# A change to a kernel

A Trainium2 kernel in raw Bass. Each change is traced through the code before it is run; then its result is given, and at the end why.

## The inputs

From the reference program:

~~~python
kernel_name = 'mk_flamingo_gated_d2_seqx_r4_4bfe82'
~~~

The reference program's inputs, by name, type and shape:

~~~text
x: float32 [4, 1024, 256]
ctx_1024: float32 [4, 77, 256]
mask_BxS2_bf0: bool [4, 77]
g_xattn: float32 [2]
g_ffn: float32 [2]
L0_xattn_Wq_c: float32 [256, 256]
L0_xattn_bq_c: float32 [256]
L0_xattn_Wk_s: float32 [256, 256]
L0_xattn_bk_s: float32 [256]
L0_xattn_Wv_s: float32 [256, 256]
L0_xattn_bv_s: float32 [256]
L0_xattn_Wq_s: float32 [256, 256]
L0_xattn_bq_s: float32 [256]
L0_xattn_Wk_c: float32 [256, 256]
L0_xattn_bk_c: float32 [256]
L0_xattn_Wv_c: float32 [256, 256]
L0_xattn_bv_c: float32 [256]
L0_xattn_Wg: float32 [256, 512]
L0_xattn_bg: float32 [256]
L0_ffn_Wr: float32 [256, 8]
L0_ffn_Wi: float32 [8, 256, 256]
L0_ffn_Wo: float32 [8, 256, 256]
L1_xattn_W: float32 [256, 256]
L1_xattn_b: float32 [256]
L1_ffn_w1_w: float32 [1024, 256]
L1_ffn_w1_s: float32 [1024]
L1_ffn_w2_w: float32 [1024, 256]
L1_ffn_w2_s: float32 [1024]
L1_ffn_h1_w: float32 [1024, 1024]
L1_ffn_h1_s: float32 [1024]
L1_ffn_h2_w: float32 [1024, 1024]
L1_ffn_h2_s: float32 [1024]
L1_ffn_w3_w: float32 [256, 1024]
L1_ffn_w3_s: float32 [256]
~~~

## The kernel

This version passes the check below. Parts that the changes do not touch are left out, as marked.

~~~python
from contextlib import ExitStack
import numpy as np
import concourse.bass as bass
from concourse import mybir
F32 = mybir.dt.float32
F32R = mybir.dt.float32r
BF16 = mybir.dt.bfloat16
I32 = mybir.dt.int32
U8 = mybir.dt.uint8
U16 = mybir.dt.uint16
ALU = mybir.AluOpType
ACT = mybir.ActivationFunctionType
X = mybir.AxisListType.X
P = 128
B, S, D, L = 4, 1024, 256, 77
KC = D // P
JT = S // P
NT = B * JT
G = 4
NG = NT // G
GN = G * P
# ... lines 22 to 24 left out
BL = B * L
# ... lines 26 to 35 left out
CHUNK = 4
NCK = [-(-n // CHUNK) for n in EB]
# ... lines 38 to 49 left out
SCALE = float(D) ** -0.5
# ... lines 51 to 56 left out
def program(nc, d):
    ctx = ExitStack()
    with ctx:
# ... lines 60 to 62 left out
        cursor = {k: v[0] for k, v in room.items()}
        bytes_of = {U8: 1, U16: 2, BF16: 2}
        def place(region, name, shape, dt=F32, at=None):
            size = int(np.prod(shape[1:])) * bytes_of.get(dt, 4)
            size = -(-size // 32) * 32
            start = cursor[region] if at is None else at
            assert start + size <= room[region][1], (name, start + size)
            cursor[region] = start + size
            return nc.alloc_sbuf_tensor_at(name, shape, dt, offset=base + start)
        def sem(name):
            return ctx.enter_context(nc.semaphore(name))
        x = place("x", "x_residual", [P, NT, D])
        ident = place("small", "identity", [P, P])
# ... lines 76 to 84 left out
        gh = place("small", "gate_half", [P, 1])
# ... lines 86 to 90 left out
        onec = place("small", "ones_column", [P, 1])
# ... lines 92 to 104 left out
        KT = place("weights", "keys_T", [P, KC, BL], at=cursor["weights"] - B * 2 * D * 4)
        QT = place("weights", "queries_T", [P, KC, BL])
        VVh = place("weights", "values_and_gate_high", [L, B, 2 * D], F32R,
# ... lines 108 to 114 stand in the diff
        ri1 = place("weights", "inv_sum", [P, JT])
# ... lines 116 to 122 stand in the diff
        ub = place("weights", "update_of_sub2char", [P, 2, D])
        P1Tl = place("weights", "probs_T_low", [L, S], F32R)
        P1Th = place("weights", "probs_T_high", [L, S], F32R, at=wo_at)
# ... lines 126 to 160 left out
        kept = cursor["weights"]
# ... lines 162 to 165 left out
        kept = cursor["weights"]
        vv = place("weights", "slot_or_none", [P, JM, E], at=M2_at + 4 * E * 4)
        cursor["weights"] = kept
        kept = cursor["weights"]
# ... lines 170 to 173 left out
        kept = cursor["weights"]
        qi = place("weights", "slot_tile_and_chunk", [P, 2, JM, 2], I32, at=rk_at)
        cursor["weights"] = kept
        kept = cursor["weights"]
        qf = place("weights", "slot_tile_and_chunk_value", [P, 2, JM, 2], at=rk_at + 2 * JM * 2 * 4)
        cursor["weights"] = kept
        kept = cursor["weights"]
        row4 = place("weights", "slot_row", [P, JM, 2], at=rmarked_at + 4 * EM * E + 160)
        cursor["weights"] = kept
        kept = cursor["weights"]
# ... lines 184 to 186 left out
        tq = place("weights", "tiles_integer", [P, E], I32)
        t1 = place("weights", "tiles", [P, 4 + E])
        t2 = place("weights", "tiles_of_two", [P, 4 + E])
        t4 = place("weights", "tiles_of_four", [P, 4 + E])
        t8 = place("weights", "tiles_so_far", [P, 4 + E])
        sbase = place("weights", "slot_base", [P, E])
        kept = cursor["weights"]
        e24 = place("weights", "tile_past_expert", [1, EM, E], at=rmarked_at)
        cursor["weights"] = kept
        kept = cursor["weights"]
        esum = place("weights", "tile_experts_past", [1, EM], at=rmarked_at + 4 * EM * E)
# ... lines 198 to 208 left out
        ctxT = place("work", "context_T", [P, KC, BL])
        E1 = place("work", "probs", [P, JT, L], at=cursor["work"] - KC * BL * 4)
# ... lines 211 to 221 stand in the diff
        xnT = place("work", "x_normalised_T", [P, KC, S])
        vf_at = cursor["work"]
# ... lines 224 to 240 stand in the diff
        marked = place("work", "marked", [P, G, 2 * E])
# ... lines 242 to 280 left out
        w1t = place("work", "context_weight", [P, KC, D])
# ... lines 282 to 284 left out
        ps = ctx.enter_context(nc.psum_tensor("psum", [P, 8, 512], F32))
# ... lines 286 to 303 left out
        proj_v = sem("projection_saved_by_vector")
# ... lines 305 to 311 stand in the diff
        vl_r = sem("values_low_ready")
# ... lines 313 to 317 left out
        stats_1 = sem("ln_stats_1_ready")
        inv_1 = sem("ln_rstd_1_ready")
        stats = sem("ln_stats_ready")
        inv = sem("ln_rstd_ready")
        xn_r = sem("x_normalised_ready")
# ... lines 323 to 338 stand in the diff
        p1l_v = sem("probs_T_low_saved")
        t2_v = sem("pooled_T_saved")
# ... lines 341 to 415 left out
        def col(name, m):
            return cols[:, COLS.index(name), m:m + 1]
# ... lines 418 to 423 left out
        class Steps:
            def __init__(self, eng, s):
                self.eng, self.s, self.start, self.n = eng, s, 0, 0
            def mark(self, ins):
                ins.then_inc(self.s, 1)
                self.n += 1
            def wait(self, back=0):
                self.eng.wait_ge(self.s, self.start + self.n - back)
            def link(self, ins):
                self.mark(ins)
                self.wait()
# ... lines 435 to 437 left out
            def leave(self, passes):
                assert self.n == self.per, (self.n, self.per)
# ... lines 440 to 445 stand in the diff
            return g == 0 and j < 2
# ... lines 447 to 517 left out
        def _(sp):
# ... lines 519 to 535 left out
            for i in range(NS):
                dst = slots[i].rearrange("(c p j) d -> p c (j d)", c=NCK[i], j=CHUNK)
# ... lines 538 to 570 left out
        def _(pe):
            mm = pe.matmul
# ... lines 573 to 576 left out
            def project(w, bank):
                for m in range(KC):
                    for k in range(KC):
                        last = mm(ps[:, bank + m, 0:BL], w[:, k, m * P:(m + 1) * P], ctxT[:, k, :],
                                  start=(k == 0), stop=(k == KC - 1))
                    last.then_inc(proj, 1)
            def score_map(w, src, bank):
                for m in range(KC):
                    for k in range(KC):
                        last = mm(ps[:, bank + m, 0:BL], wa(w)[:, k, m * P:(m + 1) * P], src[:, k, :],
# ... lines 587 to 599 stand in the diff
                if b == 0:
# ... lines 601 to 603 left out
                bank = 2 + b % 2
                for half, (src, w) in enumerate(((ctxT, "Wv_sT"), (VT, "WgT0"))):
                    o = ps[0:L, bank, half * D:(half + 1) * D]
# ... lines 607 to 619 left out
            def expert(e):
                if e == 0:
                    pe.wait_ge(exp_in, 32)
                    pe.wait_ge(val_v, 2 * B)
                if e == 2:
                    pe.wait_ge(fw_v, 2)
                if e >= 4:
                    pe.wait_ge(ex_l, e - 3)
                for m in range(KC):
                    for k in range(KC):
                        last = mm(ps[:, (e + 2) % 4, m * D:(m + 1) * D], wi[:, k, e, m * P:(m + 1) * P],
                                  wo[:, k, e, :], start=(k == 0), stop=(k == KC - 1))
                last.then_inc(ex_ps, 1)
            def a_turn(c, tiles):
                for j in tiles:
# ... lines 635 to 637 left out
                    elif c == 0:
                        pe.wait_ge(map_v, 2)
# ... lines 640 to 687 stand in the diff
                                  start=(k == 0), stop=(k == KC - 1))
# ... lines 689 to 697 left out
            def a_sum(b, j):
                if j == 0:
                    pe.wait_ge(vh_r, B)
                    pe.wait_ge(vl_r, B)
                    pe.wait_ge(p1t_v, 2 * b + 2)
                    pe.wait_ge(p1l_v, 2 * b + 2)
                    pe.wait_ge(sh_r, b + 1)
                    pe.wait_ge(sl_r, b + 1)
                n = b * JT + j
                if b == B - 1:
                    pe.wait_ge(ua_r, n)
                    pe.wait_ge(ub_r, n)
                elif n >= 2:
                    pe.wait_ge(ua_r, n - 1)
                    pe.wait_ge(ub_r, n - 1)
                t = slice(j * P, (j + 1) * P)
                first, second = sum_banks(b, j)
                mm(ps[:, first, :], P1Th[0:L, t], VVh[0:L, b, :], start=True, stop=False)
                mm(ps[:, first, :], P1Th[0:L, t], VVl[0:L, b, :], start=False, stop=False)
                mm(ps[:, first, :], P1Tl[0:L, t], VVh[0:L, b, :], start=False, stop=False)
                mm(ps[:, first, D:2 * D], IT[0:L, t], SSh[0:L, b % 2, D:2 * D], start=False, stop=False)
                mm(ps[:, first, D:2 * D], IT[0:L, t], SSl[0:L, b % 2, D:2 * D], start=False, stop=True)
                mm(ps[:, second, 0:D], IT[0:L, t], SSh[0:L, b % 2, 0:D], start=True, stop=False)
                mm(ps[:, second, 0:D], IT[0:L, t], SSl[0:L, b % 2, 0:D], start=False, stop=True).then_inc(fin, 1)
# ... lines 722 to 771 left out
            project(wa("Wq_sT"), 2)
            pe.wait_ge(aw2_in, 16)
            pe.wait_ge(proj_v, 2)
            score_map("Wq_c", KT, 4)
            pe.wait_ge(proj_v, 4)
            score_map("Wk_c", QT, 0)
            pe.wait_ge(cols_in, N_COLS)
# ... lines 779 to 802 stand in the diff
# ... lines 803 to 806 left out
# ... lines 807 to 823 stand in the diff
                    b_turn(0, 0, (0, 1))
# ... lines 825 to 836 stand in the diff
# ... lines 837 to 1121 left out
        def _(act):
            for first, end, done in ((0, 1, aw0_in), (1, 2, aw1_in), (2, 4, aw2_in), (4, len(AW), aw3_in)):
                act.dma_start(aw[:, first:end], d["aw"][:, first:end]).then_inc(done, 16)
            act.dma_start(w1t[:], d["w1T"]).then_inc(aw3_in, 16)
# ... lines 1126 to 1128 left out
            def context_projected():
                for m in range(KC):
                    act.wait_ge(proj, 7 + m)
                    act.activation(ypT[:, m, :], ps[:, m, 0:BL], ACT.Relu, bias=col("b1", m)).then_inc(proj_s, 1)
            def values_high(b):
                act.wait_ge(val_v, 2 * b + 2)
                act.activation(VVh[0:L, b, :], vf[:, b % 2, :], ACT.Copy).then_inc(vh_r, 1)
            def expert(e):
                act.wait_ge(ex_ps, e + 1)
                act.activation(wexp_h[:, :, e * D:(e + 1) * D],
                               ps[:, (e + 2) % 4, :].rearrange("p (m c) -> p m c", m=KC), ACT.Copy).then_inc(ex_h, 1)
            def a_turn(c, tiles):
                for j in tiles:
                    act.wait_ge(tp, c * JT + (j + 1))
                    act.activation(xnT[:, :, j * P:(j + 1) * P],
# ... lines 1144 to 1164 stand in the diff
                    act.activation(E1[:, j, :], E1[:, j, :], ACT.Copy, scale=ri1[:, j:j + 1]).then_inc(e1n, 1)
            def a_probs_T(c):
                for q in range(2):
                    act.wait_ge(p1t_ps, 2 * c + (q + 1))
# ... lines 1169 to 1175 stand in the diff
                if c >= 2:
                    act.wait_ge(fin, (c - 1) * JT)
                act.activation(SSh[0:L, c % 2, :], SSf[0:L, :], ACT.Copy).then_inc(sh_r, 1)
            def a_sum(b, j):
                n = b * JT + j
                act.wait_ge(fin, n + 1)
                if n >= 2:
                    act.wait_ge(ua_r, n - 1)
                    act.wait_ge(ub_r, n - 1)
                act.activation(th[:, j % 2, :], ps[:, sum_banks(b, j)[0], D:2 * D], ACT.Tanh, scale=0.5).then_inc(th_r, 1)
            def b_high(g, s, tiles):
                for j in tiles:
                    act.wait_ge(tp, NT + 1 + j + G * g)
                    act.activation(xTh[:, s, :, j * P:(j + 1) * P],
                                   ps[:, turn_bank(g, j), 0:D].rearrange("p (k c) -> p k c", k=KC), ACT.Copy
                                   ).then_inc(xh_r, 1)
            def b_logits(g):
                act.wait_ge(rt_ps, g + 1)
                act.activation(lgT[:], ps[0:E, route_bank(g), :], ACT.Copy).then_inc(rt_s, 1)
            def b_exp(g):
                act.wait_ge(lg_r, g + 1)
# ... lines 1197 to 1210 stand in the diff
                expert(e)
            a_normalise_probs(0, 0)
            a_normalise_probs(0, 1)
            act.wait_ge(it_in, 16)
            act.activation(IT[:], IT_f[:], ACT.Copy).then_inc(it_r, 1)
            for e in range(5, E):
                expert(e)
# ... lines 1218 to 1220 left out
            a_turn(1, (6, 7))
# ... lines 1222 to 1240 stand in the diff
                    b_high(0, 0, (0, 1))
# ... lines 1242 to 1254 stand in the diff
                a_probs_T(c)
            b_logits(0)
            b_exp(0)
            def examine(slices):
                for i in slices:
# ... lines 1260 to 1266 left out
                    act.activation(dump[:], low.rearrange("p n o -> p (n o)"), ACT.Copy,
                                   accum_out=lowsum[:, i:i + 1]).then_inc(ck_r, 1)
                    act.wait_ge(ck_r, i + 1)
            def c_turn(c):
                for pair in range(2):
                    act.wait_ge(tpc, 1 + pair + 2 * c)
                    act.activation(xcT_h[:, :, 2 * pair * P:(2 * pair + 2) * P],
                                   ps[:, pair, :].rearrange("p (k c) -> p k c", k=KC), ACT.Copy).then_inc(xTc_r, 1)
            def c_project(c):
                for m in range(KC):
                    act.wait_ge(xp_ps, 2 * c + m + 1)
                    act.activation(xpT[:, m, :], ps[:, 2 + m, :], ACT.Relu, bias=col("b1", m)).then_inc(xp_r, 1)
# ... lines 1279 to 1282 left out
            def c_exp(c):
                act.wait_ge(mc_r, c + 1)
                for j in range(G):
                    act.activation(EC[:, j, :], ps[:, 3, j * L:(j + 1) * L], ACT.Exp, bias=nmc[:, j:j + 1],
                                   scale=1.0).then_inc(ec_r, 1)
# ... lines 1288 to 1323 left out
            def stage_d(short):
                def turn(n):
                    for pair in range(2):
                        act.wait_ge(tp, XT0 + 1 + pair + 2 * n)
                        dst, done = (xdT_h, xh_r) if short else (xdT_f, xT_r)
# ... lines 1329 to 1331 left out
                def r_turn(s, p):
                    bank = 6 + p % 2 if p < 4 else 4 + p % 2
# ... lines 1334 to 1368 left out
                def group(n, b):
# ... lines 1370 to 1379 left out
                    for layer, (full, part) in enumerate(((hb_f, hb_h), (ha_f, ha_h))):
                        for c in range(HC):
                            q = 2 * HC * n + HC * layer + c + 1
                            act.wait_ge(d2_ps, q)
                            act.activation(full[:, c, :], ps[:, 6 + c % 2, :], ACT.Gelu,
                                           scale=sc1[:, 2 + layer, c:c + 1]).then_inc(g_r, 1)
# ... lines 1386 to 1425 left out
        def _(dve):
# ... lines 1427 to 1447 left out
            dve.memset(onec[:], 1.0).then_inc(const_ready, 1)
# ... lines 1449 to 1464 left out
            def kept_context():
# ... lines 1466 to 1468 left out
                for b in range(B):
                    st.mark(dve.tensor_scalar(yk[0:L, b, 0:D], ctxr[:, b, :], keep[:, b:b + 1], gt[0:L, 1:2],
                                              ALU.mult, ALU.mult))
                    st.mark(dve.tensor_copy(yk[0:L, b, D:D + 1], keep[:, b:b + 1]))
            def batch_stats(b, half):
                dve.wait_ge(x_in[b], 16)
# ... lines 1475 to 1498 stand in the diff
                    dve.wait_ge(vl_r, b - 1)
                dve.scalar_tensor_tensor(vf[:, b % 2, 0:D], ps[0:L, 2 + b % 2, 0:D], gh[0:L, 0:1], row("bv_s"),
                                         ALU.mult, ALU.add).then_inc(val_v, 1)
                dve.tensor_tensor(vf[:, b % 2, D:2 * D], ps[0:L, 2 + b % 2, D:2 * D], row("bg"), ALU.add
# ... lines 1503 to 1511 left out
            def expert(e):
                dve.wait_ge(ex_h, e + 1)
                dve.tensor_tensor(wexp_l[:, :, e * D:(e + 1) * D],
                                  ps[:, (e + 2) % 4, :].rearrange("p (m c) -> p m c", m=KC),
                                  wexp_h[:, :, e * D:(e + 1) * D].bitcast(F32), ALU.subtract).then_inc(ex_l, 1)
            def a_start(c, tiles):
                if tiles[0] == 0:
                    dve.wait_ge(inv_1, c + 1)
                    if c:
# ... lines 1521 to 1546 stand in the diff
                                         ALU.mult, ALU.add).then_inc(sf_v, 1)
                dve.scalar_tensor_tensor(SSf[0:L, D:2 * D], ps[0:L, 7, D:2 * D], rs2[:, 3:4], bvg[:],
                                         ALU.mult, ALU.add).then_inc(sf_v, 1)
            def a_probs_T(c):
                for q in range(2):
                    dve.wait_ge(p1t_v, 2 * c + (q + 1))
                    t = slice(q * GN, (q + 1) * GN)
                    dve.tensor_tensor(P1Tl[0:L, t], ps[0:L, 4 + q, :], P1Th[0:L, t].bitcast(F32), ALU.subtract
                                      ).then_inc(p1l_v, 1)
# ... lines 1556 to 1559 left out
            def a_sum(b, j):
                q, n = j % 2, b * JT + j
                first, second = sum_banks(b, j)
                dve.wait_ge(th_r, n + 1)
                if n >= 2:
                    wait_alone(xupd, n - 1)
                dve.scalar_tensor_tensor(ua[:, q, :], th[:, q, :], 1.0, ps[:, first, 0:D], ALU.add, ALU.mult
                                         ).then_inc(ua_r, 1)
                dve.scalar_tensor_tensor(ub[:, q, :], th[:, q, :], 1.0, ps[:, second, 0:D], ALU.subtract, ALU.mult
                                         ).then_inc(ub_r, 1)
            def a_measure(b, tiles):
                for i in tiles:
                    wait_alone(xupd, b * JT + i + 1)
                    measure(b * JT + i, G + i % G)
                    if i % G == G - 1:
                        aggregate(b * JT + i + 1 - G, G, G, stats)
# ... lines 1576 to 1579 left out
            def b_low(g, s, tiles):
                for j in tiles:
                    dve.wait_ge(xh_r, G * g + j + 1)
                    t = slice(j * P, (j + 1) * P)
                    dve.tensor_tensor(xTl[:, s, :, t], ps[:, turn_bank(g, j), 0:D].rearrange("p (k c) -> p k c", k=KC),
                                      xTh[:, s, :, t].bitcast(F32), ALU.subtract).then_inc(xT_r, 1)
            def b_route(g, s):
# ... lines 1587 to 1591 left out
                st.wait()
# ... lines 1593 to 1605 left out
            projected(1, QT, "bq_s", 2)
# ... lines 1607 to 1611 left out
# ... lines 1612 to 1628 stand in the diff
            expert(0)
            batch_stats(1, 0)
            expert(1)
# ... lines 1632 to 1639 stand in the diff
            for e in range(5, E):
                expert(e)
# ... lines 1642 to 1648 left out
            st.link(dve.tensor_tensor(wrl[:], wr[:], wrh[:].bitcast(F32), ALU.subtract))
# ... lines 1650 to 1687 stand in the diff
                    b_low(0, 0, (2, 3))
                a_measure(c - 1, (4,))
                a_sum(c - 1, 7)
                if c < B - 1:
                    a_measure(c - 1, (5,))
# ... lines 1693 to 1695 left out
            def b_add(g, s, m):
                for h in range(2):
                    for i in (2 * m, 2 * m + 1):
# ... lines 1699 to 1703 left out
                        else:
                            st.wait(back=1 - i % 2)
                        ins = dve.scalar_tensor_tensor(of(x, G * g + j), ps[:, 4 + i % 4, h * D:(h + 1) * D],
# ... lines 1707 to 1737 left out
            def c_max(c):
                dve.wait_ge(sb_ps, c + 1)
                dve.tensor_reduce(nmc[:], ps[:, 3, 0:G * L].rearrange("p (j c) -> p j c", j=G), X, ALU.max,
                                  negate=True).then_inc(mc_r, 1)
# ... lines 1742 to 2010 left out
                            if step.get("tiles") == t:
# ... lines 2012 to 2039 left out
        def _(pool):
            st = Steps(pool, pstep)
            def invert(t0, n, n_stats, ready=stats, done=inv):
                pool.wait_ge(ready, n_stats)
                v = mv[:, bass.ds(t0, n), 1:2].rearrange("p t o -> p (t o)")
                st.link(pool.tensor_tensor(veps[:, bass.ds(t0, n)], v, eps_t[:, 0:n], ALU.add))
                pool.tensor_tensor(rstd[:, bass.ds(t0, n)], veps[:, bass.ds(t0, n)], half_t[:, 0:n], ALU.pow
                                   ).then_inc(done, 1)
            pool.wait_ge(const_ready, 4)
# ... lines 2049 to 2058 stand in the diff
                    pool.wait_ge(ub_r, b * JT + (j + 1))
                    pool.tensor_tensor(xt, xt, ub[:, j % 2, :], ALU.subtract).then_inc(xupd, 1)
                    if j == 2 and b == B - 1:
# ... lines 2062 to 2069 stand in the diff
                    pool.wait_ge(d1_ps, HC * n + 2 * piece + 2)
                elif piece < 20:
# ... lines 2072 to 2099 left out
            def add(n):
# ... lines 2101 to 2163 left out
        last = w3.reshape(P, 2, HC // 2, D).transpose(1, 0, 2, 3)
# ... lines 2165 to 2167 left out
    weights = {"Wk_sT": a[pre + "Wk_s"].T, "Wq_sT": a[pre + "Wq_s"].T, "Wv_sT": a[pre + "Wv_s"].T,
               "Wq_c": a[pre + "Wq_c"], "Wk_c": a[pre + "Wk_c"], "Wv_cT": a[pre + "Wv_c"].T, "Wv_c": a[pre + "Wv_c"],
               "WgT0": wg[:, :D].T, "WgT1": wg[:, D:].T, "W1T": a["L1_xattn_W"].T}
# ... lines 2171 to 2206 left out
~~~

## The check

Each version is built for the chip and then run in the instruction-level simulator with its race detector on. The run must end, and the outputs must be finite and agree with the reference within bounds. A version can fail by a data race, a semaphore race, a deadlock, NaN or inf, wrong values, a read of memory that it has not written, or a refusal by the build. The simulator fills memory that was never written with NaN and refuses most reads of bytes that still belong to an earlier tile. The race detector takes semaphore waits and drains, with what follows from them, as order. Queue order serves between TensorE's matmuls and transposes, except in the row-tile case below; on another engine it does not order a compute instruction's write after an earlier compute instruction's read, whatever the distance. It also counts as data races, when nothing orders them, two engines on one PSUM bank and 32-partition quadrant, reads included; two matmuls from different row tiles of one tiling mode into one bank and quadrant; and two Pool instructions in which different Q7 cores both read or both write the same 16 partitions, the cores being counted from each operand's start partition. A wait on an engine's compute instruction covers its earlier compute instructions. Most reads of SBUF or PSUM bytes last written under another tensor's name are refused, padding included.

## Change 1, to the kernel above

~~~diff
--- before.py
+++ after.py
@@ -108,7 +108,7 @@
                     at=cursor["weights"] - 2 * KC * BL * 4 + B * 2 * D * 4)
         IT = place("weights", "interpolation_T", [L, S], F32R)
         IT_f = place("weights", "interpolation_T_loaded", [L, S], at=cursor["weights"] - S * 4)
-        mx2 = place("weights", "max_back", [L, 4])
+        nm2 = place("weights", "neg_max_back", [L, 1])
         rs2 = place("weights", "sum_back", [L, 4])
         nm1 = place("weights", "neg_max", [P, JT])
         rs1 = place("weights", "sum_probs", [P, JT])
@@ -116,7 +116,6 @@
         t2T = place("weights", "pooled_T", [P, KC, L])
         rgh = place("weights", "inv_sum_back_gated", [L, 1])
         bvg = place("weights", "value_bias_gate", [L, D])
-        c1rep = place("weights", "score_bias_repeated", [2, G * L], F32R)
         oner = place("weights", "ones_rows", [2, P], F32R)
         th = place("weights", "gate_tanh", [P, 2, D], at=wi_at)
         ua = place("weights", "update_of_char2sub", [P, 2, D])
@@ -211,11 +210,9 @@
         ctxr = place("work", "context", [L, B, D])
         VT = place("work", "values_T", [P, KC, BL])
         P2T = place("work", "probs_back_T", [P, JT, L], at=cursor["work"] - KC * BL * 4)
-        A1 = place("work", "score_map", [P, KC, BL])
-        A2 = place("work", "score_map_back", [P, KC, BL])
+        A12 = place("work", "score_maps_both", [P, KC, B, 2, L])
         maskT = place("work", "mask_T", [L, B], U8)
         keep = place("work", "keep", [L, B])
-        c2 = place("work", "score_bias_back", [L, B])
         xn_at = cursor["work"]
         xn = place("work", "x_normalised", [P, JT, D])
         xt_at = cursor["work"]
@@ -224,17 +221,23 @@
         vf = place("work", "values_and_gate", [L, 2, 2 * D])
         SSf = place("work", "sub2char_and_gate", [L, 2 * D], at=cursor["work"] - 4 * D * 4)
         cursor["work"] += 2 * D * 4
-        c1f = place("work", "score_bias", [2, BL], at=cursor["work"] - 4 * D * 4)
-        c1h = place("work", "score_bias_high", [2, BL], F32R)
+        c12h = place("work", "score_biases_high", [2, 2, BL], F32R, at=cursor["work"] - 4 * D * 4)
         onef = place("work", "ones", [2, P])
-        cursor["work"] += 4 * D * 4 - 2 * 1248 - P * 4
-        P2 = place("work", "probs_back", [L, S])
+        cursor["work"] += 4 * D * 4 - 2 * 1248 + 32 - P * 4
+        back_at = cursor["work"]
+        s2b = place("work", "sum_back_of_two", [P, 2, L])
+        mx3 = place("work", "max_back_of_bank", [P, 3, L], at=back_at)
+        mxl = place("work", "max_back_of_lane", [P, L])
+        s1b = place("work", "sum_back_of_lane", [P, L])
+        c12 = place("work", "score_biases_both", [2, B, 2, L], F32R)
+        cursor["work"] = back_at + S * 4
         wr = place("work", "router", [P, KC, E])
         wrh = place("work", "router_high", [P, KC, E], F32R)
         wrl = place("work", "router_low", [P, KC, E], F32R)
         lgT = place("work", "logits_T", [E, GN])
-        c1row = place("work", "score_bias_rows", [2, BL], at=cursor["work"] - GN * 4)
-        cursor["work"] += GN * 4 - 1248
+        kept = cursor["work"]
+        c12f = place("work", "score_biases", [2, 2, BL], at=kept - GN * 4)
+        cursor["work"] = kept
         lg = place("work", "logits", [P, G, 2 * E])
         top = place("work", "top8", [P, G, E])
         want = place("work", "to_mark", [P, G, E])
@@ -305,7 +308,6 @@
         proj_s = sem("projection_saved_by_scalar")
         map_ps = sem("score_maps_in_psum")
         map_v = sem("score_maps_saved")
-        bias_r = sem("score_bias_repeated_ready")
         val_ps = sem("values_in_psum")
         val_v = sem("values_saved")
         vh_r = sem("values_high_ready")
@@ -323,16 +325,20 @@
         tp = sem("x_transposed_in_psum")
         xT_r = sem("x_transposed_saved")
         xupd = sem("x_updated")
-        s2_ps = sem("scores_back_in_psum")
-        s2_b = sem("scores_back_bias_ready")
+        mx_r = sem("max_back_of_lane_ready")
+        mt_ps = sem("max_back_T_in_psum")
+        nm2_r = sem("neg_max_back_ready")
+        mb_ps = sem("neg_max_back_rows_in_psum")
+        p2d_r = sem("scores_back_less_max_ready")
+        sb2_r = sem("sum_back_of_lane_ready")
+        rs_ps = sem("sum_back_in_psum")
+        rsr_r = sem("inv_sum_back_ready")
         p2_r = sem("probs_back_ready")
-        s1b_ps = sem("scores_in_psum")
+        s1b_ps = sem("scores_both_in_psum")
         nm_r = sem("neg_max_ready")
         e1_r = sem("probs_ready")
         ri_r = sem("inv_sum_ready")
         e1n = sem("probs_normalised")
-        p2t_ps = sem("probs_back_T_in_psum")
-        p2t_v = sem("probs_back_T_saved")
         r2_ps = sem("pooled_in_psum")
         p1t_ps = sem("probs_T_in_psum")
         p1t_v = sem("probs_T_high_saved")
@@ -440,6 +446,12 @@
                 self.start, self.n = self.first + passes * self.per, 0
         def sum_banks(b, j):
             return (2, 3) if b == B - 1 else (j % 2, 2 + j % 2)
+        BANKS = (2, 0, 1)
+        def bank_tiles(g):
+            return range(3 * g, min(3 * g + 3, JT))
+        def both(g):
+            n = len(bank_tiles(g))
+            return ps[:, 4 + g, 0:n * 2 * L].rearrange("p (j t c) -> p t j c", t=2, c=L)
         def turn_bank(g, j):
             return 4 + j % 2 if g == 0 else j % 2
         def first_turn(g, j):
@@ -587,13 +599,9 @@
                                   start=(k == 0), stop=(k == KC - 1))
                     last.then_inc(map_ps, 1)
             def score_biases():
-                for k in range(KC):
-                    last = mm(ps[0:2, 7, 0:BL], col("bq_c", k).broadcast_to([P, 2]), KT[:, k, :],
-                              start=(k == 0), stop=(k == KC - 1))
-                last.then_inc(map_ps, 1)
-                for b in range(B):
+                for n, (name, src) in enumerate((("bq_c", KT), ("bk_c", QT))):
                     for k in range(KC):
-                        last = mm(ps[0:L, 7, BL + b:BL + b + 1], QT[:, k, b * L:(b + 1) * L], col("bk_c", k),
+                        last = mm(ps[0:2, 6 + n, 0:BL], col(name, k).broadcast_to([P, 2]), src[:, k, :],
                                   start=(k == 0), stop=(k == KC - 1))
                 last.then_inc(map_ps, 1)
             def values(b):
@@ -640,48 +648,51 @@
                     else:
                         pe.wait_ge(e1_r, c * JT)
                     transposes(xn[:, j, :], 4 + j % 2, tp)
-            def a_back_scores(c):
+            def a_both_scores(c, g):
                 pe.wait_ge(xT_r, (c + 1) * JT)
                 if c == 0:
-                    pe.wait_ge(map_v, 5)
+                    pe.wait_ge(map_v, 6)
+                elif g == 2:
+                    pe.wait_ge(t2_v, c)
                 else:
+                    pe.wait_ge(p1t_v, 2 * c - 1 + g)
+                    pe.wait_ge(p1l_v, 2 * c - 1 + g)
+                tiles = bank_tiles(g)
+                n = len(tiles)
+                mm(ps[:, 4 + g, 0:n * 2 * L], oner[:],
+                   c12[:, c].rearrange("p n c -> p (n c)").unsqueeze(1).broadcast_to([2, n, 2 * L]),
+                   start=True, stop=False)
+                for i, j in enumerate(tiles):
+                    for k in range(KC):
+                        last = mm(ps[:, 4 + g, i * 2 * L:(i + 1) * 2 * L], xnT[:, k, j * P:(j + 1) * P],
+                                  A12[:, k, c].rearrange("p n c -> p (n c)"),
+                                  start=False, stop=(i == n - 1 and k == KC - 1))
+                last.then_inc(s1b_ps, 1)
+            def a_max_T(c):
+                pe.wait_ge(mx_r, c + 1)
+                if c:
                     pe.wait_ge(sf_v, 2 * c)
-                for h in range(2):
-                    for k in range(KC):
-                        last = mm(ps[0:L, 6 + h, :], A2[:, k, c * L:(c + 1) * L], xnT[:, k, h * 512:(h + 1) * 512],
-                                  start=(k == 0), stop=(k == KC - 1))
-                last.then_inc(s2_ps, 1)
-            def a_scores(c, q):
-                if q == 0:
-                    pe.wait_ge(bias_r, c + 1)
-                if c:
-                    pe.wait_ge(p1t_v, 2 * c - 1 + q)
-                    pe.wait_ge(p1l_v, 2 * c - 1 + q)
-                mm(ps[:, 4 + q, 0:G * L], oner[:], c1rep[:], start=True, stop=False)
-                for i in range(G):
-                    j = q * G + i
-                    for k in range(KC):
-                        last = mm(ps[:, 4 + q, i * L:(i + 1) * L], xnT[:, k, j * P:(j + 1) * P],
-                                  A1[:, k, c * L:(c + 1) * L], start=False, stop=(i == G - 1 and k == KC - 1))
-                last.then_inc(s1b_ps, 1)
-            def a_probs_back_T(c):
-                pe.wait_ge(p2_r, 2 * c + 2)
-                for j in range(JT):
-                    last = pe.transpose(ps[:, 6 + j // G, (j % G) * L:(j % G + 1) * L],
-                                        P2[:, j * P:(j + 1) * P], ident[0:L, 0:L])
-                    if j % G == G - 1:
-                        last.then_inc(p2t_ps, 1)
+                pe.transpose(ps[0:L, 7, 0:P], mxl[:], ident[:]).then_inc(mt_ps, 1)
+            def a_max_rows(c):
+                pe.wait_ge(nm2_r, c + 1)
+                mm(ps[:, 7, P:P + L], nm2[:].broadcast_to([L, P]), ident[0:L, 0:L], start=True, stop=True
+                   ).then_inc(mb_ps, 1)
+            def a_sum_back(c):
+                pe.wait_ge(sb2_r, c + 1)
+                mm(ps[0:L, 7, 2 * P:2 * P + 1], s1b[:], onec[:], start=True, stop=True).then_inc(rs_ps, 1)
             def a_pool(c, k):
-                for j in range(JT):
-                    if k == 0 and j % G == 0:
-                        pe.wait_ge(p2t_v, 2 * c + (j // G + 1))
-                    last = mm(ps[:, 6, k * L:(k + 1) * L], xn[:, j, k * P:(k + 1) * P], P2T[:, j, :],
-                              start=(j == 0), stop=(j == JT - 1))
+                for i, g in enumerate(BANKS):
+                    if k == 0:
+                        pe.wait_ge(p2_r, 3 * c + i + 1)
+                    for j in bank_tiles(g):
+                        last = mm(ps[:, 6, (4 + k) * L:(5 + k) * L], xn[:, j, k * P:(k + 1) * P], P2T[:, j, :],
+                                  start=(j == 6), stop=(j == 5))
                 last.then_inc(r2_ps, 1)
             def a_sub2char(c):
                 if c == 0:
                     pe.wait_ge(fw_v, 2)
                 pe.wait_ge(t2_v, c + 1)
+                pe.wait_ge(rsr_r, c + 1)
                 for h, w in enumerate(("Wv_cT", "Wv_c")):
                     for k in range(KC):
                         last = mm(ps[0:L, 7, h * D:(h + 1) * D], t2T[:, k, :], wa(w)[:, k, :],
@@ -779,24 +790,26 @@
             score_biases()
             pe.wait_ge(aw3_in, 32)
             project(wa("Wv_sT"), 2)
+            pe.wait_ge(map_v, 4)
+            project(w1t, 0)
             a_turn(0, range(JT))
             values(0)
             values(1)
-            a_back_scores(0)
-            a_scores(0, 0)
+            for g in BANKS:
+                a_both_scores(0, g)
             values(2)
-            a_scores(0, 1)
             values(3)
-            pe.wait_ge(map_v, 4)
-            project(w1t, 0)
-            a_probs_back_T(0)
+            a_max_T(0)
+            a_max_rows(0)
             gate_product()
             expert(0)
             a_pool(0, 0)
             expert(1)
             a_pool(0, 1)
-            for e in range(2, 5):
+            for e in range(2, 4):
                 expert(e)
+            a_sum_back(0)
+            expert(4)
             a_sub2char(0)
             for e in range(5, E):
                 expert(e)
@@ -807,17 +820,20 @@
             pe.wait_ge(ex_l, E)
             pe.wait_ge(it_r, 1)
             for c in range(1, B):
-                a_back_scores(c)
-                a_scores(c, 0)
+                for g in BANKS[:2]:
+                    a_both_scores(c, g)
                 a_sum(c - 1, 0)
-                a_scores(c, 1)
+                a_both_scores(c, BANKS[2])
                 a_sum(c - 1, 1)
-                a_probs_back_T(c)
+                a_max_T(c)
                 a_sum(c - 1, 2)
+                a_max_rows(c)
+                a_sum(c - 1, 3)
                 a_pool(c, 0)
-                a_sum(c - 1, 3)
+                a_sum(c - 1, 4)
                 a_pool(c, 1)
-                a_sum(c - 1, 4)
+                a_sum(c - 1, 5)
+                a_sum_back(c)
                 if c < B - 1:
                     a_turn(c + 1, (0, 1))
                 else:
@@ -825,12 +841,11 @@
                 a_sub2char(c)
                 if c < B - 1:
                     a_turn(c + 1, (2, 3))
-                a_sum(c - 1, 5)
+                a_sum(c - 1, 6)
                 if c < B - 1:
                     a_turn(c + 1, (4, 5))
                 else:
                     b_turn(0, 0, (2, 3))
-                a_sum(c - 1, 6)
                 if c < B - 1:
                     a_turn(c + 1, (6, 7))
                 a_sum(c - 1, 7)
@@ -1144,21 +1159,15 @@
                                    ps[:, 4 + j % 2, 0:D].rearrange("p (k c) -> p k c", k=KC), ACT.Copy
                                    ).then_inc(xT_r, 1)
             def a_exp_back(c):
-                act.wait_ge(s2_b, c + 1)
-                for h in range(2):
-                    act.activation(P2[:, h * 512:(h + 1) * 512], ps[0:L, 6 + h, :], ACT.Exp, bias=mx2[:, 2:3],
-                                   scale=1.0, accum_out=rs2[:, h:h + 1]).then_inc(p2_r, 1)
-            def a_exp(c, tiles):
-                for j in tiles:
-                    if j % G == 0:
-                        act.wait_ge(nm_r, 2 * c + (j // G + 1))
-                    act.activation(E1[:, j, :], ps[:, 4 + j // G, (j % G) * L:(j % G + 1) * L], ACT.Exp,
+                for i, g in enumerate(BANKS):
+                    t = slice(3 * g, 3 * g + len(bank_tiles(g)))
+                    act.wait_ge(p2d_r, 3 * c + i + 1)
+                    act.activation(P2T[:, t, :], P2T[:, t, :], ACT.Exp).then_inc(p2_r, 1)
+            def a_exp(c, g):
+                act.wait_ge(nm_r, 3 * c + BANKS.index(g) + 1)
+                for i, j in enumerate(bank_tiles(g)):
+                    act.activation(E1[:, j, :], both(g)[:, 0, i, :], ACT.Exp,
                                    bias=nm1[:, j:j + 1], scale=1.0, accum_out=rs1[:, j:j + 1]).then_inc(e1_r, 1)
-            def a_probs_back_T(c):
-                for q in range(2):
-                    act.wait_ge(p2t_ps, 2 * c + (q + 1))
-                    act.activation(P2T[:, q * G:(q + 1) * G, :],
-                                   ps[:, 6 + q, 0:G * L].rearrange("p (j c) -> p j c", j=G), ACT.Copy).then_inc(p2t_v, 1)
             def a_normalise_probs(c, q):
                 act.wait_ge(ri_r, 2 * c + (q + 1))
                 for j in range(q * G, (q + 1) * G):
@@ -1169,7 +1178,7 @@
                     act.activation(P1Th[0:L, q * GN:(q + 1) * GN], ps[0:L, 4 + q, :], ACT.Copy).then_inc(p1t_v, 1)
             def a_pooled(c):
                 act.wait_ge(r2_ps, 2 * c + 2)
-                act.activation(t2T[:], ps[:, 6, 0:KC * L].rearrange("p (k c) -> p k c", k=KC), ACT.Copy
+                act.activation(t2T[:], ps[:, 6, 4 * L:(4 + KC) * L].rearrange("p (k c) -> p k c", k=KC), ACT.Copy
                                ).then_inc(t2_v, 1)
             def a_sub2char(c):
                 act.wait_ge(sf_v, 2 * c + 2)
@@ -1197,14 +1206,14 @@
                 act.activation(pex[:], lsub[:], ACT.Exp).then_inc(ee_r, 1)
             act.wait_ge(cols_in, N_COLS)
             a_turn(0, range(JT))
+            context_projected()
             values_high(0)
             values_high(1)
-            a_exp_back(0)
             values_high(2)
             values_high(3)
-            context_projected()
-            a_exp(0, range(JT))
-            a_probs_back_T(0)
+            for g in BANKS:
+                a_exp(0, g)
+            a_exp_back(0)
             expert(0)
             a_pooled(0)
             for e in range(1, 5):
@@ -1222,19 +1231,18 @@
             a_sub2char(0)
             a_probs_T(0)
             for c in range(1, B):
+                a_exp(c, BANKS[0])
+                a_sum(c - 1, 0)
+                a_exp(c, BANKS[1])
+                a_sum(c - 1, 1)
+                a_exp(c, BANKS[2])
+                a_sum(c - 1, 2)
                 a_exp_back(c)
-                a_exp(c, (0, 1))
-                a_sum(c - 1, 0)
-                a_exp(c, (2, 3))
-                a_sum(c - 1, 1)
-                a_exp(c, (4, 5))
-                a_probs_back_T(c)
-                a_sum(c - 1, 2)
-                a_exp(c, (6, 7))
                 a_sum(c - 1, 3)
+                a_sum(c - 1, 4)
+                a_normalise_probs(c, 0)
                 a_pooled(c)
-                a_normalise_probs(c, 0)
-                a_sum(c - 1, 4)
+                a_sum(c - 1, 5)
                 if c < B - 1:
                     a_turn(c + 1, (0, 1))
                 else:
@@ -1242,13 +1250,12 @@
                 a_sub2char(c)
                 if c < B - 1:
                     a_turn(c + 1, (2, 3))
-                a_sum(c - 1, 5)
+                a_sum(c - 1, 6)
                 if c < B - 1:
                     a_turn(c + 1, (4, 5))
                 else:
                     b_high(0, 0, (2, 3))
                 a_normalise_probs(c, 1)
-                a_sum(c - 1, 6)
                 if c < B - 1:
                     a_turn(c + 1, (6, 7))
                 a_sum(c - 1, 7)
@@ -1475,24 +1482,21 @@
                 for j in range(G):
                     measure(b * JT + half * G + j, j)
                 aggregate(b * JT + half * G, G, 0, stats_1)
-            def score_bias(c):
-                if c:
-                    dve.wait_ge(s1b_ps, 2 * c)
-                dve.tensor_copy(c1rep[:].rearrange("p (j c) -> p j c", j=G),
-                                c1row[:, c * L:(c + 1) * L].unsqueeze(1).broadcast_to([2, G, L])).then_inc(bias_r, 1)
             def score_maps():
-                for n, (dst, bank) in enumerate(((A1, 4), (A2, 0))):
+                for n, bank in enumerate((4, 0)):
                     for m in range(KC):
                         dve.wait_ge(map_ps, 2 * n + m + 1)
-                        dve.tensor_scalar(dst[:, m, :], ps[:, bank + m, 0:BL], SCALE, None, ALU.mult).then_inc(map_v, 1)
-                dve.wait_ge(map_ps, 6)
-                st.link(dve.tensor_scalar(c1f[:], ps[0:2, 7, 0:BL], SCALE, None, ALU.mult))
-                st.link(dve.tensor_copy(c1h[:], c1f[:]))
-                st.link(dve.tensor_tensor(c1f[:], c1f[:], c1h[:].bitcast(F32), ALU.subtract))
-                st.link(dve.tensor_scalar(c1row[:], c1h[:].bitcast(F32), ident[0:2, 0:1], None, ALU.mult))
-                st.link(dve.scalar_tensor_tensor(c1row[:], c1f[:], ident[0:2, 1:2], c1row[:], ALU.mult, ALU.add))
-                score_bias(0)
-                dve.tensor_scalar(c2[:], ps[0:L, 7, BL:BL + B], SCALE, None, ALU.mult).then_inc(map_v, 1)
+                        dve.tensor_scalar(A12[:, m, :, n, :], ps[:, bank + m, 0:BL].rearrange("p (b c) -> p b c", b=B),
+                                          SCALE, None, ALU.mult).then_inc(map_v, 1)
+                dve.wait_ge(map_ps, 5)
+                st.link(dve.tensor_scalar(c12f[:], ps[0:2, 6:8, 0:BL], SCALE, None, ALU.mult))
+                st.link(dve.tensor_copy(c12h[:], c12f[:]))
+                st.link(dve.tensor_tensor(c12f[:], c12f[:], c12h[:].bitcast(F32), ALU.subtract))
+                st.link(dve.tensor_scalar(c12f[:], c12f[:], ident[0:2, 1:2], None, ALU.mult))
+                for n in range(2):
+                    dve.scalar_tensor_tensor(c12[:, :, n, :], c12h[:, n, :].bitcast(F32).rearrange("p (b c) -> p b c", b=B),
+                                             ident[0:2, 0:1], c12f[:, n, :].rearrange("p (b c) -> p b c", b=B),
+                                             ALU.mult, ALU.add).then_inc(map_v, 1)
             def values(b):
                 dve.wait_ge(val_ps, b + 1)
                 if b >= 2:
@@ -1521,26 +1525,37 @@
                         dve.wait_ge(r2_ps, 2 * c)
                 for j in tiles:
                     normalise(c * JT + j, xn[:, j, :])
-            def a_max_back(c):
-                dve.wait_ge(s2_ps, c + 1)
-                st.link(dve.tensor_reduce(mx2[:, 0:1], ps[0:L, 6:8, :], mybir.AxisListType.XY, ALU.max))
-                st.link(dve.tensor_scalar(mx2[:, 1:2], mx2[:, 0:1], c2[:, c:c + 1], None, ALU.add))
-                dve.tensor_tensor(mx2[:, 2:3], c2[:, c:c + 1], mx2[:, 1:2], ALU.subtract).then_inc(s2_b, 1)
-            def a_max(c, q):
-                dve.wait_ge(s1b_ps, 2 * c + (q + 1))
-                dve.tensor_reduce(nm1[:, q * G:(q + 1) * G],
-                                  ps[:, 4 + q, 0:G * L].rearrange("p (j c) -> p j c", j=G), X, ALU.max,
+            def a_max_back(c, g):
+                dve.wait_ge(s1b_ps, 3 * c + BANKS.index(g) + 1)
+                st.mark(dve.tensor_reduce(mx3[:, g, :], both(g)[:, 1].rearrange("p j c -> p c j"), X, ALU.max))
+            def a_max_lane(c):
+                st.wait()
+                dve.tensor_reduce(mxl[:], mx3[:].rearrange("p g c -> p c g"), X, ALU.max).then_inc(mx_r, 1)
+            def a_max_all(c):
+                dve.wait_ge(mt_ps, c + 1)
+                dve.tensor_reduce(nm2[:], ps[0:L, 7, 0:P], X, ALU.max, negate=True).then_inc(nm2_r, 1)
+            def a_less_max(c):
+                dve.wait_ge(mb_ps, c + 1)
+                st.link(dve.tensor_copy(mxl[:], ps[:, 7, P:P + L]))
+                for i, g in enumerate(BANKS):
+                    n = len(bank_tiles(g))
+                    dve.wait_ge(e1_r, c * JT + (2, 5, JT)[i])
+                    dve.tensor_tensor(P2T[:, 3 * g:3 * g + n, :], both(g)[:, 1],
+                                      mxl[:].unsqueeze(1).broadcast_to([P, n, L]), ALU.add).then_inc(p2d_r, 1)
+            def a_max(c, g):
+                dve.wait_ge(s1b_ps, 3 * c + BANKS.index(g) + 1)
+                dve.tensor_reduce(nm1[:, 3 * g:3 * g + len(bank_tiles(g))], both(g)[:, 0], X, ALU.max,
                                   negate=True).then_inc(nm_r, 1)
             def a_sums(c):
-                dve.wait_ge(p2_r, 2 * c + 2)
-                st.link(dve.tensor_tensor(rs2[:, 2:3], rs2[:, 0:1], rs2[:, 1:2], ALU.add))
-                st.link(dve.reciprocal(rs2[:, 3:4], rs2[:, 2:3]))
-                st.link(dve.tensor_scalar(rgh[:], rs2[:, 3:4], gh[0:L, 0:1], None, ALU.mult))
+                dve.wait_ge(rs_ps, c + 1)
+                st.link(dve.reciprocal(rs2[:, 3:4], ps[0:L, 7, 2 * P:2 * P + 1]))
+                dve.tensor_scalar(rgh[:], rs2[:, 3:4], gh[0:L, 0:1], None, ALU.mult).then_inc(rsr_r, 1)
             def a_inverse(c, q):
-                dve.wait_ge(e1_r, c * JT + (q + 1) * G)
+                dve.wait_ge(e1_r, c * JT + (6, JT)[q])
                 dve.reciprocal(ri1[:, q * G:(q + 1) * G], rs1[:, q * G:(q + 1) * G]).then_inc(ri_r, 1)
             def a_sub2char(c):
                 dve.wait_ge(so_ps, c + 1)
+                dve.wait_ge(rsr_r, c + 1)
                 if c:
                     dve.wait_ge(sl_r, c)
                 dve.scalar_tensor_tensor(SSf[0:L, 0:D], ps[0:L, 7, 0:D], rgh[:, 0:1], row("bv_c"),
@@ -1612,17 +1627,19 @@
             gates()
             values(0)
             values(1)
-            a_max_back(0)
+            for g in BANKS:
+                a_max_back(0, g)
+            a_max_lane(0)
             values_low(0)
             values_low(1)
-            a_max(0, 0)
-            a_max(0, 1)
-            score_bias(1)
+            for g in BANKS:
+                a_max(0, g)
             values(2)
             values(3)
+            a_max_all(0)
             values_low(2)
             values_low(3)
-            a_sums(0)
+            a_less_max(0)
             a_inverse(0, 0)
             a_inverse(0, 1)
             gate_product()
@@ -1632,8 +1649,9 @@
             batch_stats(1, 1)
             expert(2)
             kept_context()
-            for e in range(3, 5):
-                expert(e)
+            expert(3)
+            a_sums(0)
+            expert(4)
             a_start(1, range(4))
             a_sub2char(0)
             a_start(1, range(4, JT))
@@ -1650,38 +1668,40 @@
             for c in range(1, B):
                 if c < B - 1:
                     batch_stats(c + 1, 0)
-                a_max_back(c)
-                a_max(c, 0)
+                for g in BANKS[:2]:
+                    a_max_back(c, g)
+                    a_max(c, g)
+                a_sum(c - 1, 0)
+                a_max_back(c, BANKS[2])
+                a_max_lane(c)
+                a_max(c, BANKS[2])
+                a_max_all(c)
+                a_sum(c - 1, 1)
+                a_less_max(c)
+                a_sum(c - 1, 2)
                 if c < B - 1:
                     batch_stats(c + 1, 1)
                 if c >= 2:
                     a_measure(c - 2, (6, 7))
-                a_sum(c - 1, 0)
-                a_max(c, 1)
-                if c < B - 1:
-                    score_bias(c + 1)
-                a_sums(c)
-                a_sum(c - 1, 1)
                 a_inverse(c, 0)
-                a_sum(c - 1, 2)
-                a_measure(c - 1, (0,))
                 a_inverse(c, 1)
                 a_sum(c - 1, 3)
-                a_measure(c - 1, (1,))
+                a_measure(c - 1, (0, 1))
+                a_sum(c - 1, 4)
+                a_measure(c - 1, (2,))
                 if c < B - 1:
                     a_start(c + 1, range(4))
                 else:
                     dve.wait_ge(r2_ps, 2 * B)
                     b_norm(0, 0, range(G))
-                a_sum(c - 1, 4)
+                a_sums(c)
+                a_sum(c - 1, 5)
                 a_sub2char(c)
                 if c < B - 1:
                     a_start(c + 1, range(4, JT))
                 else:
                     b_low(0, 0, (0, 1))
-                a_measure(c - 1, (2,))
                 a_sub2char_low(c)
-                a_sum(c - 1, 5)
                 a_measure(c - 1, (3,))
                 a_sum(c - 1, 6)
                 if c == B - 1:
@@ -2049,10 +2069,21 @@
             invert(0, JT, 2, stats_1, inv_1)
             invert(JT, JT, 4, stats_1, inv_1)
             pool.wait_ge(inv_1, 2)
+            def sum_back(c):
+                pool.wait_ge(p2_r, 3 * c + 3)
+                st.link(pool.tensor_tensor(s2b[:], P2T[:, 0:2, :], P2T[:, 2:4, :], ALU.add))
+                st.link(pool.tensor_tensor(s2b[:], s2b[:], P2T[:, 4:6, :], ALU.add))
+                st.link(pool.tensor_tensor(s2b[:], s2b[:], P2T[:, 6:8, :], ALU.add))
+                pool.tensor_tensor(s1b[:], s2b[:, 0, :], s2b[:, 1, :], ALU.add).then_inc(sb2_r, 1)
+            sum_back(0)
             for b in range(B):
-                if b + 2 < B:
-                    invert((b + 2) * JT, JT, 2 * b + 6, stats_1, inv_1)
                 for j in range(JT):
+                    if j == 3 and b + 1 < B:
+                        sum_back(b + 1)
+                    if j == 4 and b + 2 < B:
+                        invert((b + 2) * JT, JT, 2 * b + 6, stats_1, inv_1)
+                    if j == 4 and 1 <= b < B - 1:
+                        invert((b - 1) * JT + G, G, 2 * b)
                     xt = of(x, b * JT + j)
                     pool.wait_ge(ua_r, b * JT + (j + 1))
                     st.link(pool.tensor_tensor(xt, xt, ua[:, j % 2, :], ALU.add))
@@ -2062,8 +2093,6 @@
                         invert((b - 1) * JT + G, G, 2 * b)
                     if j == JT - 2:
                         invert(b * JT, G, 2 * b + 1)
-                if b < B - 2:
-                    invert(b * JT + G, G, 2 * b + 2)
             def piece_free(r):
                 n, piece = r // NCHECK, r % NCHECK
                 if piece < 4:
~~~

### Trace

1. Hunks in order.
- Weights: `mx2` becomes `nm2` [L,1] (both pad to 32 bytes); `c1rep` goes.
- Work: `A1`, `A2` become `A12` [P,KC,B,2,L]; `c2` goes; `c12h`, `s2b`, `mx3`, `mxl`, `s1b`, `c12` take the place of `c1f`, `c1h`, `P2`; `c12f` replaces `c1row`.
- Semaphores: `bias_r`, `s2_ps`, `s2_b`, `p2t_ps`, `p2t_v` go; `mx_r`, `mt_ps`, `nm2_r`, `mb_ps`, `p2d_r`, `sb2_r`, `rs_ps`, `rsr_r` come.
- Helpers: `BANKS = (2, 0, 1)`, `both(g)` on bank 4+g.
- PE: biases into banks 6 and 7, joint scores in 4, 5, 6, max transposes and sums in 7, pooling at bank 6 columns 308 to 461; loop order.
- Act, DVE, Pool: matching bodies, loop order, `sum_back`, moved `invert`.

2. Space. A12 is 2·4·2·77·4 = 4928 bytes; A1 and A2 were 2·2464 = 4928. `c2` frees 32. c12h: 2·308·4 = 2464 bytes, placed at the end of vf minus 4096; the formula: cursor was V+8192 after `SSf` (4·D·4 = 4096 back, size 2048, then += 2048). So c12h spans V+4096 to V+6560, padded to 2464 (77·32). onef adds 512: V+7072. Then `4096 - 2496 + 32 - 512` = 1120, giving V+8192. Consistent: 2464+512+1120 = 4096. The back region is 4096 bytes: s2b 616 padded 640; mx3 924 padded 928 at the same start, then mxl 308→320 at 928, s1b 320 at 1248, c12 2464 at 1568 ending 4032. It fits in 4096.

3. Overlaps. mx3 covers 0 to 928 and s2b 0 to 640. mxl, s1b and c12 share no byte with these two. c12h lies under vf's second half, vf[:,1,:] (V+2048·1... vf is [L,2,512], 4096 bytes in all, V to V+4096). The SSf statement places at cursor−4096, the cursor being V+4096, so SSf sits at V, ends V+2048, and `+= 2*D*4` gives V+4096.

4. Step 3 corrects step 2: c12h at `cursor - 4*D*4` is V itself, so c12h overlaps vf and ends V+2464; onef ends V+2976; +1120 gives V+4096. vf's partitions 0 and 1 are thus shared with c12h. Old c1f sat there likewise. Reads of c12h finish in score_maps on DVE, whose last two ops increment map_v; then values(0) writes vf on DVE. Is the write of vf after a read of c12h on one engine ordered? The race rule needs a wait. values(b) waits `val_ps >= b+1`; PE's values(0) comes after `pe.wait_ge(map_v, 4)`, not 6. The c12h reads raise map_v to 5 and 6. In PE order `values(0)`, `values(1)` precede `a_both_scores`, which waits map_v 6. Does anything else chain? a_turn(0) waits lines partly hidden, with `elif c == 0: pe.wait_ge(map_v, 2)`.

5. What closed it before? Old c1f at the same V was read under st.link, so DVE waited; the later op, c1row, was chained too, and every c1f and c1h read was linked. Now the final two `scalar_tensor_tensor` ops read c12h (V to V+2464, partitions 0–1) and only increment map_v. Next on DVE: lines between score_maps and values(0): `gates()` and hidden lines 1607–1611. gates is not printed in full; a st.link or st.wait there waits on the Steps semaphore. 6. In the printed code, vf's first half needs VT, which comes from the third projection; PE issues `project(wa("Wv_sT"), 2)` after `score_biases()`, so its DVE save can only follow the bias work if DVE drains in that order. The lines deciding this (601–603, 1607–1611) are left out, so no fault is claimed.

7. Can both rows of the bias be right? c12 is `c12h*ident[0:2,0:1] + c12f`: row 0 takes the high part, row 1 the low part, since c12f was scaled by `ident[0:2,1:2]`. The `oner` matmul sums both rows. map_ps reaches 4+1 = 5 and map_v 4+2 = 6, matching waits 5 and 6. The moved `project(w1t, 0)` still yields proj 7 and 8; banks 0 and 1 are free at map_v 4.

8. E1 lies on ctxT, and `values(2)`, `values(3)` read ctxT after the joint scores. Could `a_exp(0, 2)` overwrite it early? On Act it follows `values_high(3)`, which waits `val_v` 8, hence DVE after val_ps 4, hence PE. P2T lies on VT: its first write follows mb_ps 1, after values(3) on PE.

9. Banks 4 to 6. Widths are 462, 462 and 308 columns, under 512. Bank 6 goes first: DVE takes both maxima; Act waits nm_r 3c+1; `a_less_max` then waits e1_r c·8+2, 5, 8, matching 2, 3, 3 tiles. Act is then in another bank. PE's next write to bank 6 is pooling, after p2_r, which follows p2d_r and the Act reads. For c≥1, bank 6 waits t2_v c (pooled copy), banks 4 and 5 wait p1t_v and p1l_v 2c−1+g. A turn into 4 and 5 follows a_pool on PE, so DVE's reads are covered.

10. Pooling accumulates tiles 6,7,0,…,5 with start at 6 and stop at 5. The k=1 start clears bits only; the Trainium skill's PSUM page says data stays, so k=0's columns 308–384 survive.

11. Bank 7: transposed max, DVE reduce, nm2_r, row matmul, mb_ps, copy, then the sum column after sb2_r (Pool after Act after DVE), and a_sub2char after rsr_r. The next a_max_T waits sf_v 2c. Each hand-over is waited. The row matmul gives nm2[c] on every partition, a per-column negative maximum; its lhsT broadcast resembles `col(...).broadcast_to`.

12. s2b over mx3: can DVE write mx3(c+1) while Pool reads s2b? DVE waits s1b_ps for c+1; PE issued those scores after `a_sum_back(c)`, which waited sb2_r. In the other direction Pool waits p2_r, behind mx_r. Both are ordered, and every byte of mx3 is rewritten before a_max_lane reads it. mxl, s1b, nm2 and rs2 reuse follow the same chains.

13. Deadlock, c=1: Pool halts at j=3 of b=0 for p2_r 6. That needs DVE a_less_max(1) after a_sum(0,1), and Act a_sum(0,2), which need only earlier updates. DVE then wants xupd 2 for a_sum(0,3), 3 for a_sum(0,4) and tile 2's measure: tiles 0–2, already done. a_start(2) needs inv_1 3: Pool at j=4 after tile 3, with stats_1 6 supplied by batch_stats(2,1) earlier. a_sums follows a_sum_back, after PE a_sum(0,5) needing ua_r 4. No cycle. c=0: sum_back(0) needs stats_1 4, supplied before DVE expert(2), ahead of a_sums(0).

14. Last trip, c=3: b=2, j=4 inverts batch 1's second half at stats 4, supplied by a_measure(1,(6,7)). The inv order is as before: first half, then second of the previous batch. a_inverse(c,0) waits count 6, covering tiles 6,7,0–3.

15. c12f is 2464 bytes from lgT's start, so 416 bytes past lgT, over lg and beyond. Whether lg has an early fill is not shown. The routing stage writes those later in the kernel; no printed line reads them first.

16. Operands: DVE takes at most one PSUM tensor input in each new operation; Pool touches SBUF only; the bias rhs is 3-D, [2,n,154], against a 2-D output of equal count. The Trainium skill states no refusal of that, which leaves some risk without proving legality.

17. Weighing: no shown line gives a race, cycle or wrong value. The riskiest access is DVE's mx3 write over s2b, closed by `pe.wait_ge(sb2_r, c + 1)` ahead of the next scores; the c12h/vf and c12f/lg overlays rest partly on unseen lines. The forecast is a pass.

Verdict before the run: it passes the check (chance of passing: 77 in 100).

### Result

The version passed the check.

## Why change 1 passed

A near version deadlocked:

~~~text
DeadlockException: Deadlock detected!
simulate(): machine quiescent with 14 timeline(s) still parked — deadlock:
  Core 0: DVE waits for PL, PL waits for DVE.
  The program has branches, so an instruction said to be still to come may never run.
  Core 0: DVE is stuck at I-14392 (TensorScalarPtr, kernel.py:1581): x_updated (Sem145) is 8 and must be >= 9. PL I-17731 (TensorTensor, kernel.py:2089) would add 1, but comes 4 instructions after I-17724, where PL is stuck; 55 more instructions would add to it.
  Core 0: PL is stuck at
~~~

From that version to this one:

~~~diff
--- before.py
+++ after.py
@@ -2083,4 +2083,6 @@
                     if j == 4 and b + 2 < B:
                         invert((b + 2) * JT, JT, 2 * b + 6, stats_1, inv_1)
+                    if j == 4 and 1 <= b < B - 1:
+                        invert((b - 1) * JT + G, G, 2 * b)
                     xt = of(x, b * JT + j)
                     pool.wait_ge(ua_r, b * JT + (j + 1))
@@ -2092,6 +2094,4 @@
                     if j == JT - 2:
                         invert(b * JT, G, 2 * b + 1)
-                if b < B - 2:
-                    invert(b * JT + G, G, 2 * b + 2)
             def piece_free(r):
                 n, piece = r // NCHECK, r % NCHECK
~~~

The place most easily broken is Pool's inversion of batch 0's second half. The change moves `a_measure(c - 2, (6, 7))` on DVE from before `a_sum(c - 1, 0)` to after `a_sum(c - 1, 2)`.

For c=2, `a_sum(1, 2)` has n=10 and runs `wait_alone(xupd, n - 1)`, which needs 9. Only afterwards does `a_measure(0, (6, 7))` raise `stats` to 2.

In the near version Pool ended b=0 with `invert(b * JT + G, G, 2 * b + 2)`, which waits for `stats` 2 before it updates tile 8. The message fits: `x_updated` "is 8 and must be >= 9", DVE waits for PL and PL for DVE. PL's own wait is cut off; `stats` 2 is the likely one.

Here `if j == 4 and 1 <= b < B - 1:` puts that inversion in b=1, after tiles 8 to 11. `xupd` can reach 12, DVE passes 9, measures tiles 6 and 7, and supplies the count. For b=2, `stats` 4 is met likewise: `a_sum(2, 2)` needs 17, and Pool has reached 20.

The rule comes from the code: an in-order engine must not stop on a count whose producer stands behind a wait for that engine's later work.

On a chip. No chip run of this version is shown, and a pass in the simulator leaves that open.

The trace in hindsight. The forecast was right. Step 14 comes nearest: it matches `stats` 4 at b=2 to `a_measure(1,(6,7))`. It omits the DVE wait for `xupd` 17 ahead of that measure, and the b=1 trip with `stats` 2 and `xupd` 9, the two counts on which the near version stopped. Step 13's "No cycle" covers c=1 and c=0 only.

Step 2, "c12h spans V+4096 to V+6560", is false: it spans V to V+2464, as step 4 says. Step 2's cursor of V+8192 and its end of `onef` at V+7072 are false with it: they are V+4096 and V+2976. Step 3, "c12h lies under vf's second half", is false: it covers the first 2048 bytes and 416 of the second half.

Steps 4 to 6 and 15 rest on left-out lines; the pass settles the `vf` and `lg` overlay doubts, and step 16's operand doubt, for the simulator and build.

To carry over. When a producer is moved later on one engine, list the waits now in front of it, and check that the engine consuming its count has already issued the work those waits need, for the middle trip as well as the first and last.
